# A change to a kernel

A Trainium2 kernel in Tile for eight cores. Each change is traced through the code before it is run; then its result is given, and at the end why.

## The inputs

From the reference program:

~~~python
kernel_name = 'mk_adj_preln_d1_adj_r2_e1ec0a'
_drawn_inputs = setup_float32
def setup_float32(seed: int=0):
    np.random.seed(seed)
    _w = jnp.asarray
    def _rec_inputs():
        import jax
        import jax.numpy as jnp
        _gk = jax.random.key(0)
        x = -0.0002928 + 1 * jax.random.normal(jax.random.fold_in(_gk, 1), (2048, 256), jnp.float32)
        _a = jax.random.bernoulli(jax.random.fold_in(_gk, 2), 0.00390625, (2048, 2048))
        _a = jnp.logical_or(_a, jnp.swapaxes(_a, -1, -2))
        _a = jnp.logical_or(_a, jnp.eye(2048, dtype=bool))
        _af = _a.astype(jnp.float32)
        adj = _af
        return (x, adj)
    x, adj = _rec_inputs()
    def _L0_gnn_setup():
        import jax, jax.numpy as jnp
        import numpy as np
        N = 4096
        D = 256
        L = 2
        NEG_SLOPE = 0.01
        def _gat_layer(x, W, adj):
            proj = x @ W
            Wh, Ws = jnp.split(proj, 2, axis=-1)
            scores = Wh @ Ws.T
            a = jax.nn.softmax(scores, axis=-1) * adj
            out = a @ Wh
            out = out + x
            return jax.nn.leaky_relu(out, NEG_SLOPE)
        key = jax.random.key(0)
        k1, k2, k3 = jax.random.split(key, 3)
        inputs = jax.random.normal(k1, (N, D), dtype=jnp.float32)
        adj = jax.random.randint(k2, (N, N), 0, 2).astype(jnp.float32)
        W_stack = jax.random.normal(k3, (L, D, 2 * D), dtype=jnp.float32) * (1.0 / np.sqrt(D))
        return {'inputs': inputs, 'adj': adj, 'W_stack': W_stack}
    _L0_gnn_all = _L0_gnn_setup()
    _L0_gnn_in = {k: v for k, v in _L0_gnn_all.items() if k in ('W_stack',)}
    del _L0_gnn_all
    return {'x': x, 'adj': adj, 'L0_gnn_W_stack': _L0_gnn_in['W_stack']}
def setup_float32(seed=0):
    import zlib
    import numpy as np
    out = dict(_drawn_inputs(seed))
    spreads = {}
    factors = {}
    for name, (base, spread) in spreads.items():
        noise = np.random.default_rng([zlib.crc32(name.encode()), seed]).standard_normal(out[name].shape)
        drawn = base * np.exp(spread * noise) if base else spread * noise
        out[name] = jnp.asarray(drawn.astype(out[name].dtype))
    for name, factor in factors.items():
        out[name] = (out[name] * factor).astype(out[name].dtype)
    return out
def setup_inputs():
    return {k: jnp.asarray(v).astype(jnp.bfloat16) for k, v in setup_float32(0).items()}
~~~

## The kernel

This version passes the check below.

~~~python
import concourse.bass as bass
from concourse import mybir
from concourse.masks import make_identity
ALU = mybir.AluOpType
ACTF = mybir.ActivationFunctionType
AX = mybir.AxisListType.X
BF = mybir.dt.bfloat16
F32 = mybir.dt.float32
NC = 8
D = 256
N = 2048
EPS = 1e-5
def input_shard_spec():
    rows = (("core_a", "core_b", "hbm"), None)
    return {"x": rows, "adj": rows}
def kernel(tc, ins, outs):
    nc = tc.nc
    x, adj, w = ins["x"], ins["adj"], ins["L0_gnn_W_stack"]
    out = outs[0]
    v, act, pe, gp = nc.vector, nc.scalar, nc.tensor, nc.gpsimd
    with (
        tc.sbuf_pool(name="const", bufs=1) as cp,
        tc.sbuf_pool(name="work", bufs=3) as wp,
        tc.sbuf_pool(name="small", bufs=4) as sp,
        tc.psum_pool(name="ps", bufs=2) as pp,
    ):
        ident = cp.tile([128, 128], BF, name="ident")
        warm = cp.tile([128, 512], BF, name="warm")
        epsb = cp.tile([128, 1], F32, name="epsb")
        x_sb = cp.tile([128, 2, D], BF, name="x_sb")
        w_sb = cp.tile([128, 2, 2, 512], BF, name="w_sb")
        adj_sb = cp.tile([128, 2, N], BF, name="adj_sb")
        adjT = [[cp.tile([128, 8, 128], BF, name=f"adjT{i}{p}") for p in range(2)] for i in range(2)]
        hT_send = [[cp.tile([128, 2 * 128], BF, name=f"hTs{l}{t}") for t in range(2)] for l in range(2)]
        hT_all = [[cp.tile([128, 8, 2 * 128], BF, name=f"hTa{l}{t}") for t in range(2)] for l in range(2)]
        v_send = [[cp.tile([128, D], BF, name=f"vs{l}{t}") for t in range(2)] for l in range(2)]
        v_all = [[cp.tile([128, 8, D], BF, name=f"va{l}{t}") for t in range(2)] for l in range(2)]
        gT = [[cp.tile([128, 2, 128], BF, name=f"gT{l}{t}") for t in range(2)] for l in range(2)]
        h_nat = [[cp.tile([128, D], BF, name=f"h{l}{t}") for t in range(2)] for l in range(2)]
        y_send = [cp.tile([128, D], BF, name=f"ys{t}") for t in range(2)]
        y_all = [cp.tile([128, 8, D], BF, name=f"ya{t}") for t in range(2)]
        a_sb = [cp.tile([128, 2, D], BF, name=f"a{l}") for l in range(2)]
        shared = [t[:] for l in range(2) for t in hT_all[l] + v_all[l]] + [t[:] for t in y_all]
        xv = x.rearrange("(t p) d -> p t d", p=128)
        nc.sync.dma_start(out=x_sb[:, 0, :], in_=xv[:, 0, :])
        act.dma_start(out=x_sb[:, 1, :], in_=xv[:, 1, :])
        wv = w.rearrange("l (k p) e -> p l k e", p=128)
        nc.sync.dma_start(out=w_sb[:, 0], in_=wv[:, 0])
        act.dma_start(out=adj_sb[:, 0, :], in_=adj[0:128, :])
        nc.sync.dma_start(out=w_sb[:, 1], in_=wv[:, 1])
        nc.sync.dma_start(out=adj_sb[:, 1, :], in_=adj[128:256, :])
        v.memset(warm[:], 0.0)
        v.memset(epsb[:], EPS)
        make_identity(nc, ident[:])
        act.preload_act_table_set("natural_log_exp_and_others")
        def pt(shape, dt, tag, name):
            return pp.tile(shape, dt, tag=tag, name=name)
        with tc.collective(replica_groups=[list(range(NC))], shared_outs=shared, sems=10) as cc:
            sems = list(cc.sems)
            def bcast(dst, src):
                s = sems.pop(0)
                inc = cc.remote_dma_broadcast_einops(
                    dst[:], src[:], remote_sem=s, repeat="R p f -> S p R f")
                cc.wait_inc(s, inc, acquire=[dst[:]])
            wps = pt([128, 512], F32, "t", "wps")
            for _ in range(8):
                pe.matmul(wps[:], warm[:, 0:128], warm[:], start=True, stop=True)
            for t in range(2):
                st = sp.tile([128, 6], F32, name="st")
                mv = sp.tile([128, 2], F32, name="mv")
                rs = sp.tile([128, 1], F32, name="rs")
                hp = wp.tile([128, D], BF, name="hp")
                v.bn_stats(st[:], x_sb[:, t, :])
                v.bn_aggr(mv[:], st[:])
                act.activation(rs[:], mv[:, 1:2], ACTF.Ln, bias=epsb[:])
                act.activation(rs[:], rs[:], ACTF.Exp, scale=-0.5)
                v.tensor_scalar(hp[:], x_sb[:, t, :], mv[:, 0:1], rs[:], ALU.subtract, ALU.mult)
                tp = pt([128, 2, 128], BF, "t", "tp")
                for k in range(2):
                    pe.transpose(tp[:, k, :], hp[:, k * 128:(k + 1) * 128], ident[:])
                v.tensor_scalar(hT_send[0][t][:], tp[:].rearrange("p a b -> p (a b)"), 0.0, None, ALU.max)
                bcast(hT_all[0][t], hT_send[0][t])
                gp.tensor_scalar(h_nat[0][t][:], hp[:], 0.0, None, ALU.max)
            def score_weights(l):
                wt = pt([128, 4, D], BF, "t", "wt")
                wT = wp.tile([128, 4, D], BF, name="wT")
                for half in range(2):
                    for ec in range(2):
                        for dc in range(2):
                            pe.transpose(
                                wt[:, half * 2 + ec, dc * 128:(dc + 1) * 128],
                                w_sb[:, l, dc, half * 256 + ec * 128: half * 256 + ec * 128 + 128], ident[:])
                act.copy(wT[:], wt[:])
                ap_ = pt([128, 2, D], F32, "z", "ap_")
                for dc in range(2):
                    for ec in range(2):
                        pe.matmul(ap_[:, dc, :], wT[:, ec, dc * 128:(dc + 1) * 128], wT[:, 2 + ec, :],
                                  start=(ec == 0), stop=(ec == 1))
                act.copy(a_sb[l][:], ap_[:])
            def project(l, t):
                hT = hT_send[l][t]
                g = pt([128, 2, 128], F32, "z", "g")
                for dc in range(2):
                    for k in range(2):
                        pe.matmul(g[:, dc, :], a_sb[l][:, k, dc * 128:(dc + 1) * 128],
                                  hT[:, k * 128:(k + 1) * 128], start=(k == 0), stop=(k == 1))
                act.copy(gT[l][t][:], g[:])
                vp = pt([128, D], F32, "z", "vp")
                for k in range(2):
                    pe.matmul(vp[:], hT[:, k * 128:(k + 1) * 128], w_sb[:, l, k, 0:256],
                              start=(k == 0), stop=(k == 1))
                act.copy(v_send[l][t][:], vp[:])
                bcast(v_all[l][t], v_send[l][t])
            score_weights(0)
            for t in range(2):
                project(0, t)
            adj_v = adj_sb[:].rearrange("p i (r q j) -> p i q r j", r=8, q=2)
            for i in range(2):
                for p in range(2):
                    at = pt([128, 8, 128], BF, "t", "at")
                    for r in range(8):
                        pe.transpose(at[:, r, :], adj_v[:, i, p, r, :], ident[:])
                    act.copy(adjT[i][p][:], at[:])
            score_weights(1)
            def make_state(i):
                return dict(
                    nm=sp.tile([128, 2], F32, name="nm"),
                    rr=sp.tile([128, 2], F32, name="rr"),
                    z=[None, None], i=i)
            def block(l, st, p):
                i = st["i"]
                s_ps = pt([128, 8, 128], F32, "s", "s_ps")
                for half in range(2):
                    for k in range(2):
                        pe.matmul(
                            s_ps[:, half * 4:half * 4 + 4, :],
                            gT[l][i][:, k, :],
                            hT_all[l][p][:, half * 4:half * 4 + 4, k * 128:(k + 1) * 128],
                            start=(k == 0), stop=(k == 1))
                v.tensor_reduce(st["nm"][:, p:p + 1], s_ps[:].rearrange("p a b -> p (a b)"), AX, ALU.max, negate=True)
                e = wp.tile([128, 8, 128], BF, name="e")
                act.activation(e[:], s_ps[:], ACTF.Exp, bias=st["nm"][:, p:p + 1],
                               accum_out=st["rr"][:, p:p + 1])
                et = pt([128, 8, 128], BF, "t", "et")
                for r in range(8):
                    pe.transpose(et[:, r, :], e[:, r, :], ident[:])
                ptm = wp.tile([128, 8, 128], BF, name="ptm")
                v.tensor_tensor(ptm[:], et[:], adjT[i][p][:], ALU.mult)
                z = pt([128, D], F32, "z", "z")
                for r in range(8):
                    pe.matmul(z[:], ptm[:, r, :], v_all[l][p][:, r, :], start=(r == 0), stop=(r == 7))
                st["z"][p] = z
                if p == 0:
                    za = wp.tile([128, D], F32, name="za")
                    act.copy(za[:], z[:])
                    st["z"][0] = za
            def finish(l, st):
                i = st["i"]
                nm, rr = st["nm"], st["rr"]
                m = sp.tile([128, 1], F32, name="m")
                f = sp.tile([128, 2], F32, name="f")
                fr = sp.tile([128, 2], F32, name="fr")
                r = sp.tile([128, 1], F32, name="r")
                c = sp.tile([128, 2], F32, name="c")
                v.tensor_tensor(m[:], nm[:, 0:1], nm[:, 1:2], ALU.min)
                act.activation(f[:], nm[:], ACTF.Exp, bias=m[:], scale=-1.0)
                v.tensor_tensor_reduce(fr[:], f[:], rr[:], 1.0, 0.0, ALU.mult, ALU.add, r[:])
                v.reciprocal(r[:], r[:])
                v.tensor_scalar(c[:], f[:], r[:], None, ALU.mult)
                t1 = wp.tile([128, D], F32, name="t1")
                t2 = wp.tile([128, D], F32, name="t2")
                v.scalar_tensor_tensor(t1[:], st["z"][0][:], c[:, 0:1], h_nat[l][i][:], ALU.mult, ALU.add)
                v.scalar_tensor_tensor(t2[:], st["z"][1][:], c[:, 1:2], t1[:], ALU.mult, ALU.add)
                if l == 0:
                    v.scalar_tensor_tensor(h_nat[1][i][:], t2[:], 0.01, t2[:], ALU.mult, ALU.max)
                    tp = pt([128, 2, 128], BF, "t", "tp")
                    for k in range(2):
                        pe.transpose(tp[:, k, :], h_nat[1][i][:, k * 128:(k + 1) * 128], ident[:])
                    v.tensor_copy(hT_send[1][i][:], tp[:].rearrange("p a b -> p (a b)"))
                    bcast(hT_all[1][i], hT_send[1][i])
                    project(1, i)
                else:
                    lk = wp.tile([128, D], F32, name="lk")
                    v.scalar_tensor_tensor(lk[:], t2[:], 0.01, t2[:], ALU.mult, ALU.max)
                    v.tensor_tensor(y_send[i][:], lk[:], x_sb[:, i, :], ALU.add)
                    bcast(y_all[i], y_send[i])
                    ov = out.rearrange("(r t p) d -> p t r d", r=8, t=2)
                    nc.sync.dma_start(out=ov[:, i], in_=y_all[i][:])
            s0, s1 = make_state(0), make_state(1)
            block(0, s0, 0)
            block(0, s0, 1)
            block(0, s1, 0)
            finish(0, s0)
            block(0, s1, 1)
            finish(0, s1)
            s0, s1 = make_state(0), make_state(1)
            block(1, s0, 0)
            block(1, s1, 0)
            block(1, s0, 1)
            block(1, s1, 1)
            finish(1, s0)
            finish(1, s1)
~~~

## The check

Each version is built for the chip and then run in the instruction-level simulator with its race detector on. The run must end, and the outputs must be finite and agree with the reference within bounds. A version can fail by a data race, a semaphore race, a deadlock, NaN or inf, wrong values, a read of memory that it has not written, or a refusal by the build. The simulator fills memory that was never written with NaN and refuses most reads of bytes that still belong to an earlier tile. Tile gives a tile its slot at its first write; tiles of one tag take their slots in the order in which the code first writes them, while other ready work may be reordered; a deadlock over slots is found when the kernel is built.

## Change 1, to the kernel above

~~~diff
--- before.py
+++ after.py
@@ -6,10 +6,20 @@
 AX = mybir.AxisListType.X
 BF = mybir.dt.bfloat16
 F32 = mybir.dt.float32
+ET = mybir.EngineType
 NC = 8
 D = 256
 N = 2048
 EPS = 1e-5
+ORDER_0 = """
+S a  MX a  EX a  S b  MX b  EX b
+AT 00  AT 01  SW 1
+T a  MK a  S c  T b  MK b  FA a  PV a  T1 a  MX c  EX c  PV b  T2 a  AT 10
+S d  HT a  T c  G a  MX d  EX d  MK c  AT 11  PV c  FA c  T1 c
+T d  MK d  S e  PV d  MX e  T2 c  EX e  HT c  S f  G c  MX f  EX f
+T e  MK e  PV e  ZA e  S g  T f  MK f  PV f  ZA f  MX g  EX g  S h  MX h  EX h
+T g  MK g  FA e  T1 e  PV g  T h  MK h  T2 e  FA f  T1 f  PV h  T2 f
+"""
 def input_shard_spec():
     rows = (("core_a", "core_b", "hbm"), None)
     return {"x": rows, "adj": rows}
@@ -18,18 +28,22 @@
     x, adj, w = ins["x"], ins["adj"], ins["L0_gnn_W_stack"]
     out = outs[0]
     v, act, pe, gp = nc.vector, nc.scalar, nc.tensor, nc.gpsimd
+    def after(inst, earlier):
+        tc.add_manual_dep(inst.ins, earlier.ins.name,
+                          mybir.DependencyInfo(mybir.DependencyClass.Sync, mybir.DependencyReason.DATA),
+                          reason="exchange first")
     with (
         tc.sbuf_pool(name="const", bufs=1) as cp,
-        tc.sbuf_pool(name="work", bufs=3) as wp,
-        tc.sbuf_pool(name="small", bufs=4) as sp,
+        tc.sbuf_pool(name="work", bufs=4) as wp,
+        tc.sbuf_pool(name="small", bufs=8) as sp,
         tc.psum_pool(name="ps", bufs=2) as pp,
     ):
         ident = cp.tile([128, 128], BF, name="ident")
         warm = cp.tile([128, 512], BF, name="warm")
         epsb = cp.tile([128, 1], F32, name="epsb")
         x_sb = cp.tile([128, 2, D], BF, name="x_sb")
-        w_sb = cp.tile([128, 2, 2, 512], BF, name="w_sb")
-        adj_sb = cp.tile([128, 2, N], BF, name="adj_sb")
+        w_sb = [cp.tile([128, 2, 512], BF, name=f"w_sb{l}") for l in range(2)]
+        adj_sb = [cp.tile([128, N], BF, name=f"adj_sb{i}") for i in range(2)]
         adjT = [[cp.tile([128, 8, 128], BF, name=f"adjT{i}{p}") for p in range(2)] for i in range(2)]
         hT_send = [[cp.tile([128, 2 * 128], BF, name=f"hTs{l}{t}") for t in range(2)] for l in range(2)]
         hT_all = [[cp.tile([128, 8, 2 * 128], BF, name=f"hTa{l}{t}") for t in range(2)] for l in range(2)]
@@ -39,164 +53,211 @@
         h_nat = [[cp.tile([128, D], BF, name=f"h{l}{t}") for t in range(2)] for l in range(2)]
         y_send = [cp.tile([128, D], BF, name=f"ys{t}") for t in range(2)]
         y_all = [cp.tile([128, 8, D], BF, name=f"ya{t}") for t in range(2)]
-        a_sb = [cp.tile([128, 2, D], BF, name=f"a{l}") for l in range(2)]
+        w2T = cp.tile([128, 2, D], BF, name="w2T")
+        wT = cp.tile([128, 4, D], BF, name="wT")
+        a_sb = cp.tile([128, 2, D], BF, name="a_sb")
         shared = [t[:] for l in range(2) for t in hT_all[l] + v_all[l]] + [t[:] for t in y_all]
         xv = x.rearrange("(t p) d -> p t d", p=128)
-        nc.sync.dma_start(out=x_sb[:, 0, :], in_=xv[:, 0, :])
-        act.dma_start(out=x_sb[:, 1, :], in_=xv[:, 1, :])
         wv = w.rearrange("l (k p) e -> p l k e", p=128)
-        nc.sync.dma_start(out=w_sb[:, 0], in_=wv[:, 0])
-        act.dma_start(out=adj_sb[:, 0, :], in_=adj[0:128, :])
-        nc.sync.dma_start(out=w_sb[:, 1], in_=wv[:, 1])
-        nc.sync.dma_start(out=adj_sb[:, 1, :], in_=adj[128:256, :])
+        nc.sync.dma_start(out=x_sb[:], in_=xv)
+        act.dma_start(out=w_sb[0][:], in_=wv[:, 0])
+        nc.sync.dma_start(out=adj_sb[0][:], in_=adj[0:128, :])
+        nc.sync.dma_start(out=w_sb[1][:], in_=wv[:, 1])
+        adj1_load = nc.sync.dma_start(out=adj_sb[1][:], in_=adj[128:256, :])
         v.memset(warm[:], 0.0)
         v.memset(epsb[:], EPS)
         make_identity(nc, ident[:])
         act.preload_act_table_set("natural_log_exp_and_others")
         def pt(shape, dt, tag, name):
             return pp.tile(shape, dt, tag=tag, name=name)
-        with tc.collective(replica_groups=[list(range(NC))], shared_outs=shared, sems=10) as cc:
+        with (
+            tc.collective(replica_groups=[list(range(NC))], shared_outs=shared, sems=10) as cc,
+            tc.manual_schedule(engines={ET.PE, ET.Activation, ET.DVE}),
+        ):
             sems = list(cc.sems)
             def bcast(dst, src):
                 s = sems.pop(0)
                 inc = cc.remote_dma_broadcast_einops(
                     dst[:], src[:], remote_sem=s, repeat="R p f -> S p R f")
                 cc.wait_inc(s, inc, acquire=[dst[:]])
-            wps = pt([128, 512], F32, "t", "wps")
-            for _ in range(8):
-                pe.matmul(wps[:], warm[:, 0:128], warm[:], start=True, stop=True)
-            for t in range(2):
-                st = sp.tile([128, 6], F32, name="st")
-                mv = sp.tile([128, 2], F32, name="mv")
-                rs = sp.tile([128, 1], F32, name="rs")
-                hp = wp.tile([128, D], BF, name="hp")
-                v.bn_stats(st[:], x_sb[:, t, :])
-                v.bn_aggr(mv[:], st[:])
-                act.activation(rs[:], mv[:, 1:2], ACTF.Ln, bias=epsb[:])
-                act.activation(rs[:], rs[:], ACTF.Exp, scale=-0.5)
-                v.tensor_scalar(hp[:], x_sb[:, t, :], mv[:, 0:1], rs[:], ALU.subtract, ALU.mult)
+            wps = pt([128, 512], F32, "z", "wps")
+            def fill(n):
+                for _ in range(n):
+                    pe.matmul(wps[:], warm[:, 0:128], warm[:], start=True, stop=True)
+            fill(6)
+            st = sp.tile([128, 2, 6], F32, name="st")
+            mv = sp.tile([128, 2, 2], F32, name="mv")
+            rs = sp.tile([128, 2], F32, name="rs")
+            hp = [wp.tile([128, D], BF, name="hp") for _ in range(2)]
+            for t in range(2):
+                v.bn_stats(st[:, t, :], x_sb[:, t, :])
+            for t in range(2):
+                v.bn_aggr(mv[:, t, :], st[:, t, :])
+            act.activation(rs[:], mv[:, :, 1], ACTF.Ln, bias=epsb[:])
+            act.activation(rs[:], rs[:], ACTF.Exp, scale=-0.5)
+            wt = pt([128, 2, D], BF, "t", "wt")
+            for ec in range(2):
+                for dc in range(2):
+                    pe.transpose(wt[:, ec, dc * 128:(dc + 1) * 128],
+                                 w_sb[0][:, dc, 256 + ec * 128: 384 + ec * 128], ident[:])
+            act.copy(w2T[:], wt[:])
+            for t in range(2):
+                v.tensor_scalar(hp[t][:], x_sb[:, t, :], mv[:, t, 0:1], rs[:, t:t + 1], ALU.subtract, ALU.mult)
+            whT = [wp.tile([128, 2, 128], BF, name="whT") for _ in range(2)]
+            tps = []
+            for t in range(2):
                 tp = pt([128, 2, 128], BF, "t", "tp")
                 for k in range(2):
-                    pe.transpose(tp[:, k, :], hp[:, k * 128:(k + 1) * 128], ident[:])
+                    pe.transpose(tp[:, k, :], hp[t][:, k * 128:(k + 1) * 128], ident[:])
                 v.tensor_scalar(hT_send[0][t][:], tp[:].rearrange("p a b -> p (a b)"), 0.0, None, ALU.max)
                 bcast(hT_all[0][t], hT_send[0][t])
-                gp.tensor_scalar(h_nat[0][t][:], hp[:], 0.0, None, ALU.max)
-            def score_weights(l):
+            for t in range(2):
+                hT = hT_send[0][t]
+                wh = pt([128, 2, 128], F32, "s", "wh")
+                for ec in range(2):
+                    for k in range(2):
+                        pe.matmul(wh[:, ec, :], w_sb[0][:, k, ec * 128:(ec + 1) * 128],
+                                  hT[:, k * 128:(k + 1) * 128], start=(k == 0), stop=(k == 1))
+                act.copy(whT[t][:], wh[:])
+            for t in range(2):
+                hT = hT_send[0][t]
+                vp = pt([128, D], F32, "t", "vp")
+                for k in range(2):
+                    pe.matmul(vp[:], hT[:, k * 128:(k + 1) * 128], w_sb[0][:, k, 0:256],
+                              start=(k == 0), stop=(k == 1))
+                g = pt([128, 2, 128], F32, "s", "g")
+                for dc in range(2):
+                    for k in range(2):
+                        pe.matmul(g[:, dc, :], w2T[:, k, dc * 128:(dc + 1) * 128],
+                                  whT[t][:, k, :], start=(k == 0), stop=(k == 1))
+                act.copy(gT[0][t][:], g[:])
+                last = v.tensor_copy(v_send[0][t][:], vp[:])
+                bcast(v_all[0][t], v_send[0][t])
+            after(adj1_load, last)
+            for t in range(2):
+                v.tensor_scalar(h_nat[0][t][:], hp[t][:], 0.0, None, ALU.max)
+            blocks = {}
+            rows = {}
+            for n, (l, i, p) in dict(
+                a=(0, 0, 0), b=(0, 0, 1), c=(0, 1, 0), d=(0, 1, 1),
+                e=(1, 0, 0), f=(1, 1, 0), g=(1, 0, 1), h=(1, 1, 1),
+            ).items():
+                if (l, i) not in rows:
+                    rows[l, i] = dict(
+                        nm=sp.tile([128, 2], F32, name="nm"), rr=sp.tile([128, 2], F32, name="rr"), z=[None, None])
+                blocks[n] = (l, i, p, rows[l, i], {})
+            def S(n):
+                l, i, p, row, b = blocks[n]
+                b["s"] = pt([128, 8, 128], F32, "s", "s_ps")
+                for half in range(2):
+                    for k in range(2):
+                        pe.matmul(b["s"][:, half * 4:half * 4 + 4, :], gT[l][i][:, k, :],
+                                  hT_all[l][p][:, half * 4:half * 4 + 4, k * 128:(k + 1) * 128],
+                                  start=(k == 0), stop=(k == 1))
+            def MX(n):
+                l, i, p, row, b = blocks[n]
+                v.tensor_reduce(row["nm"][:, p:p + 1], b["s"][:].rearrange("p a b -> p (a b)"),
+                                AX, ALU.max, negate=True)
+            def EX(n):
+                l, i, p, row, b = blocks[n]
+                b["e"] = wp.tile([128, 8, 128], BF, name="e")
+                act.activation(b["e"][:], b["s"][:], ACTF.Exp, bias=row["nm"][:, p:p + 1],
+                               accum_out=row["rr"][:, p:p + 1])
+            def T(n):
+                l, i, p, row, b = blocks[n]
+                b["et"] = pt([128, 8, 128], BF, "t", "et")
+                for r in range(8):
+                    pe.transpose(b["et"][:, r, :], b["e"][:, r, :], ident[:])
+            def MK(n):
+                l, i, p, row, b = blocks[n]
+                b["pt"] = wp.tile([128, 8, 128], BF, name="ptm")
+                v.tensor_tensor(b["pt"][:], b["et"][:], adjT[i][p][:], ALU.mult)
+            def PV(n):
+                l, i, p, row, b = blocks[n]
+                z = pt([128, D], F32, "z", "z")
+                for r in range(8):
+                    pe.matmul(z[:], b["pt"][:, r, :], v_all[l][p][:, r, :], start=(r == 0), stop=(r == 7))
+                row["z"][p] = z
+            def ZA(n):
+                l, i, p, row, b = blocks[n]
+                za = wp.tile([128, D], F32, name="za")
+                act.copy(za[:], row["z"][p][:])
+                row["z"][p] = za
+            def FA(n):
+                l, i, p, row, b = blocks[n]
+                nm, rr = row["nm"], row["rr"]
+                m = sp.tile([128, 1], F32, name="m")
+                f = sp.tile([128, 2], F32, name="f")
+                fr = sp.tile([128, 2], F32, name="fr")
+                r = sp.tile([128, 1], F32, name="r")
+                c = row["c"] = sp.tile([128, 2], F32, name="c")
+                v.tensor_tensor(m[:], nm[:, 0:1], nm[:, 1:2], ALU.min)
+                act.activation(f[:], nm[:], ACTF.Exp, bias=m[:], scale=-1.0)
+                v.tensor_tensor_reduce(fr[:], f[:], rr[:], 1.0, 0.0, ALU.mult, ALU.add, r[:])
+                v.reciprocal(r[:], r[:])
+                v.tensor_scalar(c[:], f[:], r[:], None, ALU.mult)
+            def T1(n):
+                l, i, p, row, b = blocks[n]
+                t1 = row["t1"] = wp.tile([128, D], F32, name="t1")
+                v.scalar_tensor_tensor(t1[:], row["z"][0][:], row["c"][:, 0:1], h_nat[l][i][:], ALU.mult, ALU.add)
+            def T2(n):
+                l, i, p, row, b = blocks[n]
+                t2 = wp.tile([128, D], F32, name="t2")
+                v.scalar_tensor_tensor(t2[:], row["z"][1][:], row["c"][:, 1:2], row["t1"][:], ALU.mult, ALU.add)
+                if l == 0:
+                    v.scalar_tensor_tensor(h_nat[1][i][:], t2[:], 0.01, t2[:], ALU.mult, ALU.max)
+                    return
+                lk = wp.tile([128, D], F32, name="lk")
+                v.scalar_tensor_tensor(lk[:], t2[:], 0.01, t2[:], ALU.mult, ALU.max)
+                v.tensor_tensor(y_send[i][:], lk[:], x_sb[:, i, :], ALU.add)
+                bcast(y_all[i], y_send[i])
+                ov = out.rearrange("(r t p) d -> p t r d", r=8, t=2)
+                nc.sync.dma_start(out=ov[:, i], in_=y_all[i][:])
+            def HT(n):
+                l, i, p, row, b = blocks[n]
+                tp = pt([128, 2, 128], BF, "t", "tp")
+                for k in range(2):
+                    pe.transpose(tp[:, k, :], h_nat[1][i][:, k * 128:(k + 1) * 128], ident[:])
+                act.copy(hT_send[1][i][:], tp[:].rearrange("p a b -> p (a b)"))
+                bcast(hT_all[1][i], hT_send[1][i])
+            def G(n):
+                l, i, p, row, b = blocks[n]
+                hT = hT_send[1][i]
+                g = pt([128, 2, 128], F32, "z", "g")
+                for dc in range(2):
+                    for k in range(2):
+                        pe.matmul(g[:, dc, :], a_sb[:, k, dc * 128:(dc + 1) * 128],
+                                  hT[:, k * 128:(k + 1) * 128], start=(k == 0), stop=(k == 1))
+                act.copy(gT[1][i][:], g[:])
+                vp = pt([128, D], F32, "z", "vp")
+                for k in range(2):
+                    pe.matmul(vp[:], hT[:, k * 128:(k + 1) * 128], w_sb[1][:, k, 0:256],
+                              start=(k == 0), stop=(k == 1))
+                act.copy(v_send[1][i][:], vp[:])
+                bcast(v_all[1][i], v_send[1][i])
+            def AT(n):
+                i, p = int(n[0]), int(n[1])
+                adj_v = adj_sb[i][:].rearrange("p (r q j) -> p q r j", r=8, q=2)
+                at = pt([128, 8, 128], BF, "t", "at")
+                for r in range(8):
+                    pe.transpose(at[:, r, :], adj_v[:, p, r, :], ident[:])
+                act.copy(adjT[i][p][:], at[:])
+            def SW(n):
                 wt = pt([128, 4, D], BF, "t", "wt")
-                wT = wp.tile([128, 4, D], BF, name="wT")
                 for half in range(2):
                     for ec in range(2):
                         for dc in range(2):
                             pe.transpose(
                                 wt[:, half * 2 + ec, dc * 128:(dc + 1) * 128],
-                                w_sb[:, l, dc, half * 256 + ec * 128: half * 256 + ec * 128 + 128], ident[:])
+                                w_sb[1][:, dc, half * 256 + ec * 128: half * 256 + ec * 128 + 128], ident[:])
                 act.copy(wT[:], wt[:])
                 ap_ = pt([128, 2, D], F32, "z", "ap_")
                 for dc in range(2):
                     for ec in range(2):
                         pe.matmul(ap_[:, dc, :], wT[:, ec, dc * 128:(dc + 1) * 128], wT[:, 2 + ec, :],
                                   start=(ec == 0), stop=(ec == 1))
-                act.copy(a_sb[l][:], ap_[:])
-            def project(l, t):
-                hT = hT_send[l][t]
-                g = pt([128, 2, 128], F32, "z", "g")
-                for dc in range(2):
-                    for k in range(2):
-                        pe.matmul(g[:, dc, :], a_sb[l][:, k, dc * 128:(dc + 1) * 128],
-                                  hT[:, k * 128:(k + 1) * 128], start=(k == 0), stop=(k == 1))
-                act.copy(gT[l][t][:], g[:])
-                vp = pt([128, D], F32, "z", "vp")
-                for k in range(2):
-                    pe.matmul(vp[:], hT[:, k * 128:(k + 1) * 128], w_sb[:, l, k, 0:256],
-                              start=(k == 0), stop=(k == 1))
-                act.copy(v_send[l][t][:], vp[:])
-                bcast(v_all[l][t], v_send[l][t])
-            score_weights(0)
-            for t in range(2):
-                project(0, t)
-            adj_v = adj_sb[:].rearrange("p i (r q j) -> p i q r j", r=8, q=2)
-            for i in range(2):
-                for p in range(2):
-                    at = pt([128, 8, 128], BF, "t", "at")
-                    for r in range(8):
-                        pe.transpose(at[:, r, :], adj_v[:, i, p, r, :], ident[:])
-                    act.copy(adjT[i][p][:], at[:])
-            score_weights(1)
-            def make_state(i):
-                return dict(
-                    nm=sp.tile([128, 2], F32, name="nm"),
-                    rr=sp.tile([128, 2], F32, name="rr"),
-                    z=[None, None], i=i)
-            def block(l, st, p):
-                i = st["i"]
-                s_ps = pt([128, 8, 128], F32, "s", "s_ps")
-                for half in range(2):
-                    for k in range(2):
-                        pe.matmul(
-                            s_ps[:, half * 4:half * 4 + 4, :],
-                            gT[l][i][:, k, :],
-                            hT_all[l][p][:, half * 4:half * 4 + 4, k * 128:(k + 1) * 128],
-                            start=(k == 0), stop=(k == 1))
-                v.tensor_reduce(st["nm"][:, p:p + 1], s_ps[:].rearrange("p a b -> p (a b)"), AX, ALU.max, negate=True)
-                e = wp.tile([128, 8, 128], BF, name="e")
-                act.activation(e[:], s_ps[:], ACTF.Exp, bias=st["nm"][:, p:p + 1],
-                               accum_out=st["rr"][:, p:p + 1])
-                et = pt([128, 8, 128], BF, "t", "et")
-                for r in range(8):
-                    pe.transpose(et[:, r, :], e[:, r, :], ident[:])
-                ptm = wp.tile([128, 8, 128], BF, name="ptm")
-                v.tensor_tensor(ptm[:], et[:], adjT[i][p][:], ALU.mult)
-                z = pt([128, D], F32, "z", "z")
-                for r in range(8):
-                    pe.matmul(z[:], ptm[:, r, :], v_all[l][p][:, r, :], start=(r == 0), stop=(r == 7))
-                st["z"][p] = z
-                if p == 0:
-                    za = wp.tile([128, D], F32, name="za")
-                    act.copy(za[:], z[:])
-                    st["z"][0] = za
-            def finish(l, st):
-                i = st["i"]
-                nm, rr = st["nm"], st["rr"]
-                m = sp.tile([128, 1], F32, name="m")
-                f = sp.tile([128, 2], F32, name="f")
-                fr = sp.tile([128, 2], F32, name="fr")
-                r = sp.tile([128, 1], F32, name="r")
-                c = sp.tile([128, 2], F32, name="c")
-                v.tensor_tensor(m[:], nm[:, 0:1], nm[:, 1:2], ALU.min)
-                act.activation(f[:], nm[:], ACTF.Exp, bias=m[:], scale=-1.0)
-                v.tensor_tensor_reduce(fr[:], f[:], rr[:], 1.0, 0.0, ALU.mult, ALU.add, r[:])
-                v.reciprocal(r[:], r[:])
-                v.tensor_scalar(c[:], f[:], r[:], None, ALU.mult)
-                t1 = wp.tile([128, D], F32, name="t1")
-                t2 = wp.tile([128, D], F32, name="t2")
-                v.scalar_tensor_tensor(t1[:], st["z"][0][:], c[:, 0:1], h_nat[l][i][:], ALU.mult, ALU.add)
-                v.scalar_tensor_tensor(t2[:], st["z"][1][:], c[:, 1:2], t1[:], ALU.mult, ALU.add)
-                if l == 0:
-                    v.scalar_tensor_tensor(h_nat[1][i][:], t2[:], 0.01, t2[:], ALU.mult, ALU.max)
-                    tp = pt([128, 2, 128], BF, "t", "tp")
-                    for k in range(2):
-                        pe.transpose(tp[:, k, :], h_nat[1][i][:, k * 128:(k + 1) * 128], ident[:])
-                    v.tensor_copy(hT_send[1][i][:], tp[:].rearrange("p a b -> p (a b)"))
-                    bcast(hT_all[1][i], hT_send[1][i])
-                    project(1, i)
-                else:
-                    lk = wp.tile([128, D], F32, name="lk")
-                    v.scalar_tensor_tensor(lk[:], t2[:], 0.01, t2[:], ALU.mult, ALU.max)
-                    v.tensor_tensor(y_send[i][:], lk[:], x_sb[:, i, :], ALU.add)
-                    bcast(y_all[i], y_send[i])
-                    ov = out.rearrange("(r t p) d -> p t r d", r=8, t=2)
-                    nc.sync.dma_start(out=ov[:, i], in_=y_all[i][:])
-            s0, s1 = make_state(0), make_state(1)
-            block(0, s0, 0)
-            block(0, s0, 1)
-            block(0, s1, 0)
-            finish(0, s0)
-            block(0, s1, 1)
-            finish(0, s1)
-            s0, s1 = make_state(0), make_state(1)
-            block(1, s0, 0)
-            block(1, s1, 0)
-            block(1, s0, 1)
-            block(1, s1, 1)
-            finish(1, s0)
-            finish(1, s1)
+                act.copy(a_sb[:], ap_[:])
+            steps = dict(S=S, MX=MX, EX=EX, T=T, MK=MK, PV=PV, ZA=ZA, FA=FA, T1=T1, T2=T2, HT=HT, G=G, AT=AT, SW=SW)
+            words = ORDER_0.split()
+            for step, n in zip(words[0::2], words[1::2]):
+                steps[step](n)
~~~

### Trace

**1. The diff in order.**
- `ET` and `ORDER_0` are new; the string fixes the step order.
- `after` adds a Sync edge.
- The work pool goes from 3 to 4 bufs, small from 4 to 8.
- `w_sb` and `adj_sb` become lists of two tiles; `w2T`, `wT` and a single `a_sb` are const tiles.
- Input loads are merged and moved between queues; `adj1_load` is named.
- `tc.manual_schedule` covers PE, Activation and DVE.
- `wps` moves to tag `z`, with 6 matmuls.
- The layer 0 prologue uses `wh`, `g` (tag `s`) and `vp` (tag `t`), and `h_nat` moves from `gp` to `v`.
- `block`, `finish`, `project`, `score_weights` and the loop of `adj` transposes become S, MX, EX, T, MK, PV, ZA, FA, T1, T2, HT, G, AT, SW, run by the last loop.

**2. PSUM space.** Tag `t` peaks at 8·128·2 = 2048 bytes, one bank. Tag `s` peaks at 8·128·4 = 4096 bytes, two banks. Tag `z` peaks at 2·256·4 = 2048 bytes, one bank. Two slots each give 2 + 4 + 2 = 8 banks, the whole of PSUM and no more. Each matmul output stays in one bank: `s_ps` is written in halves of 4·128·4 = 2048 bytes.

**3. Loads and the manual edge.** Does `after(adj1_load, last)` close a cycle? `last` is the copy into `v_send[0][1]`, which needs `x`, `w_sb[0]`, `ident` and the statistics, and none of `adj_sb[1]`. The first reader of `adj_sb[1]` is `AT 10`, after the prologue on PE. No cycle is visible. How the builder treats an edge toward a later traced instruction is not printed, and the Trainium skill does not say.

**4. Prologue values.** Layer 0 scores are (hW1)(hW2)^T. `wh[:, ec, :]` contracts D over k, giving (hW1)^T; `w2T[:, k, dc]` is W2^T, taken from columns 256 onward; `g` contracts e and gives the D-by-rows operand that S needs. `mv[:, :, 1]` is a [128, 2] view for Ln, and `mv[:, t, 0:1]` and `rs[:, t:t + 1]` are [128, 1] F32 scalars of one dtype. `h_nat` on DVE reads `hp`, which is in SBUF. These operands are legal.

**5. Prologue slots.** Tag `t` goes `wt`, `tp`0, `tp`1, `vp`0, `vp`1. `tp`1 waits for `act.copy(w2T[:], wt[:])`, which needs only the `wt` transposes. `vp`0 waits for the DVE write of `hT_send[0][0]`, and `vp`1 for that of `hT_send[0][1]`; both precede the `vp` matmuls' own consumers on DVE. Tag `s` goes `wh`0, `wh`1, `g`0, `g`1; `g`0 waits for `whT[0]`, which ACT issues before `gT[0][0]`. Nothing waits on a later instruction of its own engine.

**6. ORDER lines 1 to 3.**
- `S a` and `S b` take the `s` slots of `g`0 and `g`1, freed by the copies to `gT[0][0]` and `gT[0][1]`. Their reads of `hT_all[0][0]` and `hT_all[0][1]` are acquired by `cc.wait_inc` in the prologue's `bcast`.
- `AT 00` and `AT 01` take the `t` slots of the two `vp`; `SW 1` takes that of `AT 00`, and its `ap_` takes the second `z` slot beside `wps`.
- `T a` follows the copy of `AT 01`; `S c` needs `MX a` and `EX a`.
- `PV a` reuses the slot of `wps`, finished after its six matmuls; `PV b` follows the `a_sb` copy.
- `FA a` comes after `MX b` and `EX b`, so both columns of `nm` and `rr` are written. `T2 a` writes `h_nat[1][0]`.

**7. ORDER line 4.** `HT a` reads `h_nat[1][0]`, already written, and writes `hT_send[1][0]`. `G a` then writes `gT[1][0]` and `v_send[1][0]`, using `a_sb` from `SW 1`. Its `g` and `vp` take the `z` slots freed by `T1 a` and `T2 a`. `AT 10` precedes `MK c`, and `AT 11` precedes `MK d`. `FA c` follows `EX d`. Slots close here.

**8. ORDER line 5, producer against consumer.** The text is `T d MK d S e PV d MX e T2 c EX e HT c S f G c MX f EX f`.

`S e` is block `e=(1, 0, 0)`, so it reads `gT[1][0]` (from `G a`) and `hT_all[1][0]` (from `HT a`). Both are ahead of it.

`S f` is block `f=(1, 1, 0)`: l=1, i=1, p=0. Its matmul is `pe.matmul(b["s"][:, half * 4:half * 4 + 4, :], gT[l][i][:, k, :], ...`, so the stationary operand is `gT[1][1]`.

Who writes `gT[1][1]` before that? The prologue writes only `gT[0][t]`. The other writer is `act.copy(gT[1][i][:], g[:])` in G. `G a` has i=0. `G c` has block `c=(0, 1, 0)`, so i=1, and it is the only writer of `gT[1][1]`. In the string `G c` comes after `S f`.

**9. Can dependency tracking repair the order?** The steps run in Python in word order, so at `S f` no write of `gT[1][1]` has been traced. A read-after-write edge has nothing to point at, and the later copy in `G c` becomes a write after the read. PE is also under `tc.manual_schedule`, and in the traced PE sequence the `S f` matmuls precede those of `G c` that produce `g`. The passing code called `project(1, i)` inside `finish(0, s1)`, before every `block(1, ...)`, so the pair was in the right order there. Here the four `S f` matmuls read a tile with no writer before them. `gT11` is a const tile of a pool with one buffer, and a tile gets its slot at its first write, so there are no valid bytes to read.

**10. What the form of failure could be.** If the read executes, it fetches bytes never written, which the simulator fills with NaN and refuses or propagates. An alternative is a builder that makes the slotless read wait for `G c`: `G c` is behind `S f` on PE, so that would be a deadlock. Which of these the builder does is not printed. The direct description is a read before the write.

**11. Remaining steps.**
- `G c` takes the `z` slots of `PV c` and `PV d`, freed by `T1 c` and `T2 c`.
- `S g` reads `hT_all[1][1]`, broadcast in `HT c`, and `gT[1][0]`.
- `S h` reads `gT[1][1]` after `G c`, so it is sound; only `S f` is early.
- `PV g` takes the slot freed by `ZA e`, and `PV h` that freed by `ZA f`. `FA e` follows `EX g`, and `FA f` follows `EX h`.
- Tags `e` and `ptm` have 4 buffers for 8 blocks; reuse starts at block e, after T and PV of block a.
- `nm` and `rr` have 8 buffers for 4 rows each.

**12. Weighing.** One fault is certain on every schedule: `S f` uses `gT[1][1]` before its sole writer `G c`. The slot chains traced hold, and the added Sync edge closes no visible cycle. The forecast is a read of memory never written at the first `S f` matmul, with a deadlock or a refusal at build as less likely forms of the same fault.

Verdict before the run: it reads memory that it has not written, or goes out of bounds (chance of passing: 3 in 100).

### Result

The version read memory that it had not written, or went out of bounds.

~~~text
concourse.bass_interp.WorkerFailure: Worker process crashed during simulation: 1 (exit code 1), 2 (exit code 1), 3 (exit code 1), 4 (exit code 1), 6 (exit code 1), 7 (exit code 1), 8 (exit code 1)
Worker 1 raised RuntimeError: Attempt to read data for sbuf tensor gT11_137 (id: 37) accessed memory that's uninitialized
(The other workers' errors are in this exception's `raised`, and on stderr.)
~~~

## Trying a fix

Steps 8 and 9 found this fault. `gT11_137` in Worker 1's message is the tile named `gT11`, `gT[1][1]`, the stationary operand of `S f`. `ORDER_0` puts `G c`, its sole writer, one step too late; the repair must put that write first.

~~~diff
--- before.py
+++ after.py
@@ -17,5 +17,5 @@
 T a  MK a  S c  T b  MK b  FA a  PV a  T1 a  MX c  EX c  PV b  T2 a  AT 10
 S d  HT a  T c  G a  MX d  EX d  MK c  AT 11  PV c  FA c  T1 c
-T d  MK d  S e  PV d  MX e  T2 c  EX e  HT c  S f  G c  MX f  EX f
+T d  MK d  S e  PV d  MX e  T2 c  EX e  HT c  G c  S f  MX f  EX f
 T e  MK e  PV e  ZA e  S g  T f  MK f  PV f  ZA f  MX g  EX g  S h  MX h  EX h
 T g  MK g  FA e  T1 e  PV g  T h  MK h  T2 e  FA f  T1 f  PV h  T2 f
~~~

`G c` now writes `gT[1][1]` before `S f` reads it, and the read gains its dependency. The `z` slots of `G c` are freed by `T1 c` and `T2 c`, both earlier; the `s` slot of `S f` is freed by `EX d`. PSUM stays at eight banks and the ten semaphores keep their order. No other word in `ORDER_0` reads a tile ahead of its writer. A hidden race or value fault remains the main risk. Chance of passing: 87 in 100.

The patched version passed the check.

The pass confirms that `G c` ahead of `S f` supplies the missing write; the patched version was not run on a chip. It cures the fault. The rest of the change stays, and no overlap that a sound order would allow between the copy to `gT[1][1]` and `S f` is lost. Another place to mend is `G` itself: split after its first copy, `S f` could stand ahead of the `vp` matmuls.

## Why change 1 failed

Dependencies form from the order in which the code issues its accesses: a read traced before the tile's write has nothing to wait for, and `tc.manual_schedule` keeps PE in that order. This rests on the code's order, and the runs agree with it. Before the change, `finish(0, s1)` called `project(1, i)` ahead of the first `block(1, ...)`.

On a chip. The matmuls of `S f` would take leftover SBUF contents as weights for that block's scores, so the code's order implies harm there too (not run).

The trace in hindsight. Step 8 decided it, and step 9 gave the reason that tracking cannot repair the order. Step 10 left open how the builder treats such a read; the message shows that the program was built and the read was refused in the simulator, so its deadlock alternative did not occur. Step 3 left open how the builder treats the manual edge on `adj1_load`; the patched version keeps that edge and passes, so it closes no cycle. The slot chains of steps 5 to 7 and 11 recount as written, and the patched version passes with them.

To carry over. When straight-line calls become an explicit step order, with or without a manual schedule, list for each step the tiles it reads and confirm that the step writing each tile, under that tile's own indices, stands earlier in the order.
